# Graph convolution on normalised features, added back to the input

A Trainium2 kernel in raw Bass, and a series of changes to it. Each change is traced through the code, then its result is given.

`Plan` orders every load and lays every row sum, block product, park and gather on one timeline, and each compute engine walks that timeline in order, taking the events it handles. The sync queue streams 512 by 512 blocks of `adj` into ten slots. The tensor engine transposes them into `pt`, the scalar and vector engines split them into `Ah` and `Al`, and three matmuls per unit accumulate a row of blocks in an `acc` bank. Blocks whose projected features do not exist yet are either held in slots or read a second time; finished partial rows are parked in SBUF and gathered later. Counting semaphores order the engines, with wait values derived from the plan, and the pool engine forms the degree factors and adds `x` to the result.

## The reference

~~~python
import numpy as np
import jax
import jax.numpy as jnp
def _softmax(x, axis=-1):
    return jax.nn.softmax(x, axis=axis)
def _gelu(x):
    return jax.nn.gelu(x, approximate=True)
def _silu(x):
    return jax.nn.silu(x)
def _sigmoid(x):
    return jax.nn.sigmoid(x)
def _layernorm(x, axis=-1, eps=1e-05):
    m = jnp.mean(x, axis=axis, keepdims=True)
    v = jnp.var(x, axis=axis, keepdims=True)
    return (x - m) / jnp.sqrt(v + eps)
def _scatter_add(tgt, idx, src, axis=0):
    return tgt.at[idx].add(src)
def _segment_sum(src, seg, n):
    return jax.ops.segment_sum(src, seg, n)
kernel_name = 'mk_adj_preln_d1_adj_r2_a7ce50'
def setup_inputs(seed: int=0):
    np.random.seed(seed)
    _w = jnp.asarray
    def _rec_inputs():
        import jax
        import jax.numpy as jnp
        _gk = jax.random.key(seed)
        x = -0.0005207 + 1.001 * jax.random.normal(jax.random.fold_in(_gk, 1), (8192, 128), jnp.float32)
        _w = (1.0 + jnp.arange(8192, dtype=jnp.float32)) ** (-0.5)
        _w = _w / _w.mean()
        _pij = jnp.clip(0.000488281 * _w[:, None] * _w[None, :], 0.0, 1.0)
        _a = jax.random.uniform(jax.random.fold_in(_gk, 2), (8192, 8192)) < _pij
        _a = jnp.logical_or(_a, jnp.eye(8192, dtype=bool))
        _af = _a.astype(jnp.float32)
        _af = _af * jax.random.uniform(jax.random.fold_in(_gk, 3), (8192, 8192), jnp.float32, 0.05, 1)
        adj = _af
        return (x, adj)
    x, adj = _rec_inputs()
    def _L0_gnn_setup():
        import jax, jax.numpy as jnp
        import numpy as np
        N = 4096
        D_IN = 128
        D_OUT = 128
        key = jax.random.key(seed)
        k1, k2, k3 = jax.random.split(key, 3)
        x = jax.random.normal(k1, (N, D_IN), dtype=jnp.float32)
        adj = jax.random.uniform(k2, (N, N), dtype=jnp.float32)
        W = jax.random.normal(k3, (D_OUT, D_IN), dtype=jnp.float32) * (1.0 / np.sqrt(D_IN))
        return {'x': x, 'adj': adj, 'W': W}
    _L0_gnn_all = _L0_gnn_setup()
    _L0_gnn_in = {k: v for k, v in _L0_gnn_all.items() if k in ('W',)}
    del _L0_gnn_all
    return {'x': x, 'adj': adj, 'L0_gnn_W': _L0_gnn_in['W']}
def reference(x, adj, L0_gnn_W):
    import jax
    import jax.numpy as jnp
    def _L0_gnn_ref(x, adj, W):
        import jax, jax.numpy as jnp
        import numpy as np
        N = 4096
        D_IN = 128
        D_OUT = 128
        A_hat = adj + jnp.eye(adj.shape[0], dtype=adj.dtype)
        d_inv_sqrt = jnp.sum(A_hat, axis=1) ** (-0.5)
        A_norm = d_inv_sqrt[:, None] * A_hat * d_inv_sqrt[None, :]
        support = x @ W.T
        out = A_norm @ support
        return jax.nn.relu(out)
    h = jnp.maximum(_layernorm(x, axis=-1), 0.0)
    x = x + _L0_gnn_ref(h, adj, L0_gnn_W)
    return x
_drawn_inputs = setup_inputs
def setup_inputs(seed=0):
    import zlib
    import numpy as np
    out = dict(_drawn_inputs(seed))
    spreads = {}
    factors = {}
    for name, (base, spread) in spreads.items():
        noise = np.random.default_rng([zlib.crc32(name.encode()), seed]).standard_normal(out[name].shape)
        drawn = base * np.exp(spread * noise) if base else spread * noise
        out[name] = jnp.asarray(drawn.astype(out[name].dtype))
    for name, factor in factors.items():
        out[name] = (out[name] * factor).astype(out[name].dtype)
    return out
~~~

## The kernel

This version passes the check below.

~~~python
import concourse.bass as bass
from concourse import mybir
from contextlib import ExitStack
F32 = mybir.dt.float32
F32R = mybir.dt.float32r
ALU = mybir.AluOpType
ACT = mybir.ActivationFunctionType
AXX = mybir.AxisListType.X
P = 128
SUB = 4
B = P * SUB
BAND = 2
SLOTS = 10
NPT = 4
NAT = 4
NACC = BAND + 1
AHEAD = 2
class Plan:
    def __init__(self, groups):
        self.groups = groups
        self.loads, self.units, events = [], [], []
        at, where, arrived = 0.0, {}, []
        def event(pos, *what):
            events.append((pos, len(events), what))
        def load(i, j, summed, used):
            arrived.append(len(self.loads) + 1.0)
            self.loads.append((i, j, summed, used))
            return len(self.loads) - 1
        def products(blocks, start, span):
            nonlocal at
            n = len(blocks) * SUB
            for q in range(n):
                i, j = blocks[q // SUB]
                m = where[i, j]
                at = max(at, start + span * q / n, arrived[m])
                event(at, "unit", len(self.units))
                self.units.append((m, i, j, q % SUB))
                if q % SUB == SUB - 1:
                    if j == min(i + BAND, groups - 1):
                        event(at, "park", i)
        for g in range(groups):
            held = [(i, g - 1) for i in range(max(0, g - 1 - BAND), g)] if g else []
            left = [(g, j) for j in range(g)]
            far = [(g, j) for j in range(g + BAND + 1, groups)]
            near = [(g, j) for j in range(min(g + BAND, groups - 1), g - 1, -1)]
            key = {b: (len(held) + m) / (len(held) + len(left)) for m, b in enumerate(left)}
            key |= {b: (m + 0.5) / len(far) for m, b in enumerate(far)}
            for b in sorted(key, key=key.get) + near:
                where[b] = load(*b, True, b not in far)
                for s in range(SUB):
                    event(arrived[-1] + s / SUB, "sum", where[b], s)
            start = g * groups + 1.0
            for k, what in enumerate(("normalise", "turn", "turned", "project")):
                event(start + k, what, g)
            products(held + left, start + 1.2, groups - 1.2)
            event((g + 1) * groups + 1.0, "scale", g)
        g = groups
        start = g * groups + 1.0
        products([(i, g - 1) for i in range(max(0, g - 1 - BAND), g)], start + 1.2, SUB)
        done = []
        for i in range(groups - BAND - 1):
            blocks = [(i, j) for j in range(i + BAND + 1, groups)]
            for b in blocks:
                where[b] = load(*b, False, True)
            products(blocks, at, len(blocks))
            event(at, "gather", i)
            done.append((at, i))
        rest = [i for i in range(groups - BAND - 1, groups)]
        for i in rest:
            pos = start + 8 + 2 * (i - rest[0])
            event(pos, "gather", i)
            done.append((pos, i))
        for pos, i in done:
            event(pos + 0.6, "turn out", i)
            event(pos + 1.2, "finish", i)
        self.timeline = [what for _, _, what in sorted(events)]
        self.finishes = [w[1] for w in self.timeline if w[0] == "finish"]
        last_use, first = {}, {}
        for pos, e in enumerate(self.timeline):
            m = e[1] if e[0] == "sum" else self.units[e[1]][0] if e[0] == "unit" else None
            if m is not None:
                last_use[m] = pos
        holds = [None] * SLOTS
        self.slots, self.evicted = [], []
        for n in range(len(self.loads)):
            s = min(range(SLOTS), key=lambda s: (-1, s) if holds[s] is None else (last_use[holds[s]], s))
            self.slots.append(s)
            self.evicted.append(holds[s])
            holds[s] = n
def sums_on_act(n, s):
    return s % 2 == 0
def gcn_kernel(nc, x, adj, w, out):
    N, D = x.shape
    G = N // B
    EPS = 1e-5
    plan = Plan(G)
    units, timeline = plan.units, plan.timeline
    x_v = x.rearrange("(g s p) d -> g p s d", s=SUB, p=P)
    out_v = out.rearrange("(g s p) d -> g p s d", s=SUB, p=P)
    adj_v = adj.rearrange("(g s p) c -> g p s c", s=SUB, p=P)
    ctx = ExitStack()
    with ctx:
        def sb(name, shape, dt=F32):
            return ctx.enter_context(nc.sbuf_tensor(name, shape, dt))
        def pb(name):
            return ctx.enter_context(nc.psum_tensor(name, [P, B], F32))
        def sem(name):
            return ctx.enter_context(nc.semaphore(name))
        A = [sb(f"A{r}", [P, SUB, B]) for r in range(SLOTS)]
        Ah = [sb(f"Ah{r}", [P, B], F32R) for r in range(NAT)]
        Al = [sb(f"Al{r}", [P, B], F32R) for r in range(NAT)]
        Sh = sb("Sh", [P, G, SUB, D], F32R)
        Sl = sb("Sl", [P, G, SUB, D], F32R)
        parked = sb("parked", [P, G, B])
        partial = sb("partial", [P, G, SUB, G])
        degree = sb("degree", [P, G, SUB])
        factor = sb("factor", [P, G, SUB])
        minus_half = sb("minus_half", [P, SUB])
        ident = sb("ident", [P, P])
        w_rows = sb("w_rows", [P, D])
        wT = sb("wT", [P, P])
        xg = sb("xg", [P, SUB, D])
        h = sb("h", [P, SUB, D])
        hT = sb("hT", [P, B])
        raw = sb("raw", [P, SUB, D])
        scaled = sb("scaled", [P, SUB, D])
        stats = sb("stats", [P, SUB, 6])
        moments = sb("moments", [P, SUB, 2])
        variance = sb("variance", [P, SUB])
        minus_mean = sb("minus_mean", [P, SUB])
        rstd = sb("rstd", [P, SUB])
        shift = sb("shift", [P, SUB])
        junk = sb("junk", [P, 2, B], mybir.dt.bfloat16)
        total, fin = hT, scaled
        pt = [pb(f"pt{r}") for r in range(NPT)]
        acc = [pb(f"acc{r}") for r in range(NACC)]
        aux = pb("aux")
        block_in = [sem(f"block_in{r}") for r in range(SLOTS)]
        w_in = sem("w_in")
        x_in = sem("x_in")
        stored = sem("stored")
        ident_ready = sem("ident_ready")
        consts_ready = sem("consts_ready")
        wT_made = sem("wT_made")
        wT_ready = sem("wT_ready")
        eye_added = sem("eye_added")
        transposed = sem("transposed")
        high_ready = sem("high_ready")
        low_ready = sem("low_ready")
        multiplied = sem("multiplied")
        act_summed = sem("act_summed")
        dve_summed = sem("dve_summed")
        parked_ready = sem("parked_ready")
        stats_ready = sem("stats_ready")
        moments_ready = sem("moments_ready")
        var_ready = sem("var_ready")
        rstd_ready = sem("rstd_ready")
        shift_ready = sem("shift_ready")
        h_ready = sem("h_ready")
        h_turned = sem("h_turned")
        hT_ready = sem("hT_ready")
        projected = sem("projected")
        raw_ready = sem("raw_ready")
        degree_ready = sem("degree_ready")
        factor_ready = sem("factor_ready")
        scaled_ready = sem("scaled_ready")
        sh_ready = sem("sh_ready")
        s_ready = sem("s_ready")
        total_ready = sem("total_ready")
        out_turned = sem("out_turned")
        relu_ready = sem("relu_ready")
        fin_ready = sem("fin_ready")
        act_sum_no, dve_sum_no = {}, {}
        for e in timeline:
            if e[0] == "sum":
                to = act_sum_no if sums_on_act(*e[1:]) else dve_sum_no
                to[e[1:]] = len(to) + 1
        act_sums_by, dve_sums_by, diagonal_by = {}, {}, {}
        for (n, s), k in act_sum_no.items():
            act_sums_by[n] = k
        for (n, s), k in dve_sum_no.items():
            dve_sums_by[n] = k
        group_of = [i for i, _, _, _ in plan.loads]
        last_unit = {}
        for k, (n, i, j, t) in enumerate(units):
            last_unit[n] = k
        uses = []
        for n in range(len(plan.loads)):
            m = plan.evicted[n]
            uses.append(1 if m is None else uses[m] + 1)
        parks = [e[1] for e in timeline if e[0] == "park"]
        gathers = [e[1] for e in timeline if e[0] == "gather"]
        rereads = G - BAND - 1
        def first_of_run(k):
            return k == 0 or units[k][1] != units[k - 1][1]
        opened = {}
        bank_of = []
        user, emptied, seen = [None] * NACC, [0] * NACC, 0
        open_bank = {}
        second = set()
        ends = {}
        for e in timeline:
            if e[0] == "unit":
                k = e[1]
                i = units[k][1]
                if i not in open_bank:
                    b = i % NACC
                    opened[k] = emptied[b]
                    open_bank[i] = b
                bank_of.append(open_bank[i])
                ends[i] = k
            elif e[0] == "park" or (e[0] == "gather" and e[1] < rereads):
                seen += 1
                emptied[open_bank.pop(e[1])] = seen
        bank_last = set()
        tail = {}
        for k, u in enumerate(units):
            i = u[1]
            phase = plan.loads[u[0]][2]
            tail[i, phase] = k
        bank_last = set(tail.values())
        row_end = tail
        def gather_no(m):
            return gathers.index([i for i in gathers if i < rereads][m - 1]) + 1
        def block_there(eng, n):
            eng.wait_ge(block_in[plan.slots[n]], 16 * uses[n])
        block = ctx.enter_context(nc.Block())
        @block.sync
        def _(sp):
            sp.dma_start(w_rows[:], w[:, :]).then_inc(w_in, 16)
            for n, (i, j, summed, used) in enumerate(plan.loads):
                if summed and n % G == 0:
                    g = n // G
                    if g >= 1:
                        sp.wait_ge(h_ready, g)
                    sp.dma_start(xg[:], x_v[g]).then_inc(x_in, 16)
                m = plan.evicted[n]
                if m is not None:
                    if m in act_sums_by:
                        sp.wait_ge(act_summed, act_sums_by[m])
                    if m in dve_sums_by:
                        sp.wait_ge(dve_summed, dve_sums_by[m])
                    if m in last_unit:
                        sp.wait_ge(transposed, last_unit[m] + 1)
                sp.dma_start(A[plan.slots[n]][:], adj_v[i][:, :, j * B:(j + 1) * B]).then_inc(
                    block_in[plan.slots[n]], 16)
        @block.gpsimd
        def _(pool):
            nc.gpsimd.memset(ident[:], 0.0).then_inc(consts_ready, 1)
            pool.wait_ge(consts_ready, 1)
            nc.gpsimd.affine_select(out=ident[:], in_=ident[:], compare_op=ALU.not_equal, fill=1.0, base=0,
                                    pattern=[[-1, P]], channel_multiplier=1).then_inc(ident_ready, 1)
            nc.gpsimd.memset(minus_half[:], -0.5).then_inc(consts_ready, 1)
            pool.wait_ge(ident_ready, 1)
            pool.wait_ge(consts_ready, 2)
            eyes, fins = 0, 0
            for e in timeline:
                if e[0] == "sum" and plan.loads[e[1]][0] == plan.loads[e[1]][1]:
                    n, s = e[1:]
                    block_there(pool, n)
                    tile = A[plan.slots[n]][:, s, s * P:(s + 1) * P]
                    nc.gpsimd.tensor_tensor(out=tile, in0=tile, in1=ident[:], op=ALU.add).then_inc(eye_added, 1)
                elif e[0] == "normalise":
                    g = e[1]
                    pool.wait_ge(var_ready, g + 1)
                    if g >= 1:
                        pool.wait_ge(h_ready, g)
                    nc.gpsimd.tensor_tensor(out=rstd[:], in0=variance[:], in1=minus_half[:],
                                            op=ALU.pow).then_inc(rstd_ready, 1)
                    pool.wait_ge(rstd_ready, g + 1)
                    nc.gpsimd.tensor_tensor(out=shift[:], in0=minus_mean[:], in1=rstd[:],
                                            op=ALU.mult).then_inc(shift_ready, 1)
                elif e[0] == "scale":
                    g = e[1]
                    pool.wait_ge(degree_ready, g + 1)
                    nc.gpsimd.tensor_tensor(out=factor[:, g, :], in0=degree[:, g, :], in1=minus_half[:],
                                            op=ALU.pow).then_inc(factor_ready, 1)
                    pool.wait_ge(factor_ready, g + 1)
                    pool.wait_ge(raw_ready, g + 1)
                    nc.gpsimd.tensor_tensor(out=scaled[:], in0=raw[:],
                                            in1=factor[:, g, :].unsqueeze(2).broadcast_to([P, SUB, D]),
                                            op=ALU.mult).then_inc(scaled_ready, 1)
                    pool.wait_ge(scaled_ready, g + 1)
                    nc.gpsimd.tensor_copy(Sh[:, g], scaled[:]).then_inc(sh_ready, 1)
                    pool.wait_ge(sh_ready, g + 1)
                    nc.gpsimd.tensor_tensor(out=Sl[:, g], in0=scaled[:], in1=Sh[:, g].bitcast(F32),
                                            op=ALU.subtract).then_inc(s_ready, 1)
                elif e[0] == "finish":
                    fins += 1
                    pool.wait_ge(relu_ready, fins)
                    pool.wait_ge(x_in, 16 * (G + fins))
                    nc.gpsimd.tensor_tensor(out=fin[:], in0=fin[:], in1=xg[:], op=ALU.add).then_inc(fin_ready, 1)
        @block.scalar
        def _(act):
            act.wait_ge(wT_made, 1)
            nc.scalar.copy(wT[:], aux[:, 0:P]).then_inc(wT_ready, 1)
            fins = 0
            for e in timeline:
                if e[0] == "unit":
                    k = e[1]
                    act.wait_ge(transposed, k + 1)
                    if k >= NAT:
                        act.wait_ge(multiplied, k - NAT + 1)
                    nc.scalar.copy(Ah[k % NAT][:], pt[k % NPT][:]).then_inc(high_ready, 1)
                elif e[0] == "sum" and sums_on_act(*e[1:]):
                    n, s = e[1:]
                    i, j = plan.loads[n][:2]
                    block_there(act, n)
                    if i == j:
                        act.wait_ge(eye_added, SUB * i + s + 1)
                    no = act_sum_no[n, s]
                    if no > 2:
                        act.wait_ge(act_summed, no - 2)
                    nc.scalar.activation(junk[:, no % 2, :], A[plan.slots[n]][:, s, :], ACT.Copy,
                                         accum_out=partial[:, i, s, j:j + 1]).then_inc(act_summed, 1)
                elif e[0] == "normalise":
                    g = e[1]
                    act.wait_ge(shift_ready, g + 1)
                    for s in range(SUB):
                        last = nc.scalar.activation(h[:, s, :], xg[:, s, :], ACT.Relu, bias=shift[:, s:s + 1],
                                                    scale=rstd[:, s:s + 1])
                    last.then_inc(h_ready, 1)
                elif e[0] == "turned":
                    g = e[1]
                    act.wait_ge(h_turned, g + 1)
                    nc.scalar.copy(hT[:], aux[:]).then_inc(hT_ready, 1)
                elif e[0] == "project":
                    g = e[1]
                    act.wait_ge(projected, g + 1)
                    if g >= 1:
                        act.wait_ge(scaled_ready, g)
                    nc.scalar.copy(raw[:], aux[:]).then_inc(raw_ready, 1)
                elif e[0] == "finish":
                    i = e[1]
                    act.wait_ge(out_turned, fins + 1)
                    if fins >= 1:
                        act.wait_ge(stored, 16 * fins)
                    for s in range(SUB):
                        last = nc.scalar.activation(fin[:, s, :], aux[:, s * D:(s + 1) * D], ACT.Relu,
                                                    scale=factor[:, i, s:s + 1])
                    last.then_inc(relu_ready, 1)
                    if fins == 0:
                        act.wait_ge(h_ready, G)
                    else:
                        act.wait_ge(fin_ready, fins)
                    act.dma_start(xg[:], x_v[i]).then_inc(x_in, 16)
                    fins += 1
                    act.wait_ge(fin_ready, fins)
                    act.dma_start(out_v[i], fin[:]).then_inc(stored, 16)
            act.wait_ge(stored, 16 * G)
        @block.vector
        def _(dve):
            fins = 0
            for e in timeline:
                if e[0] == "unit":
                    k = e[1]
                    dve.wait_ge(high_ready, k + 1)
                    nc.vector.tensor_tensor(out=Al[k % NAT][:], in0=pt[k % NPT][:], in1=Ah[k % NAT][:].bitcast(F32),
                                            op=ALU.subtract).then_inc(low_ready, 1)
                elif e[0] == "sum" and not sums_on_act(*e[1:]):
                    n, s = e[1:]
                    i, j = plan.loads[n][:2]
                    block_there(dve, n)
                    if i == j:
                        dve.wait_ge(eye_added, SUB * i + s + 1)
                    nc.vector.tensor_reduce(partial[:, i, s, j:j + 1], A[plan.slots[n]][:, s, :], AXX,
                                            ALU.add).then_inc(dve_summed, 1)
                elif e[0] == "normalise":
                    g = e[1]
                    dve.wait_ge(x_in, 16 * (g + 1))
                    if g >= 1:
                        dve.wait_ge(h_ready, g)
                    for s in range(SUB):
                        last = nc.vector.bn_stats(stats[:, s, :], xg[:, s, :])
                    last.then_inc(stats_ready, 1)
                    dve.wait_ge(stats_ready, g + 1)
                    for s in range(SUB):
                        last = nc.vector.bn_aggr(moments[:, s, :], stats[:, s, :])
                    last.then_inc(moments_ready, 1)
                    dve.wait_ge(moments_ready, g + 1)
                    nc.vector.tensor_scalar(minus_mean[:], moments[:, :, 0], -1.0, None, ALU.mult)
                    nc.vector.tensor_scalar(variance[:], moments[:, :, 1], EPS, None, ALU.add).then_inc(var_ready, 1)
                elif e[0] == "scale":
                    g = e[1]
                    lasts = [n for n in range(len(plan.loads)) if group_of[n] == g and plan.loads[n][2]]
                    dve.wait_ge(act_summed, max(act_sums_by[n] for n in lasts))
                    dve.wait_ge(dve_summed, max(dve_sums_by[n] for n in lasts))
                    nc.vector.tensor_reduce(degree[:, g, :], partial[:, g, :, :], AXX, ALU.add).then_inc(degree_ready, 1)
                elif e[0] == "park":
                    i = e[1]
                    dve.wait_ge(multiplied, row_end[i, True] + 1)
                    nc.vector.tensor_copy(parked[:, i, :], acc[i % NACC][:]).then_inc(parked_ready, 1)
                elif e[0] == "gather":
                    i = e[1]
                    if fins >= 1:
                        dve.wait_ge(out_turned, fins)
                    if i < rereads:
                        dve.wait_ge(multiplied, row_end[i, False] + 1)
                        nc.vector.tensor_tensor(out=total[:], in0=acc[i % NACC][:], in1=parked[:, i, :],
                                                op=ALU.add).then_inc(total_ready, 1)
                    else:
                        dve.wait_ge(parked_ready, parks.index(i) + 1)
                        nc.vector.tensor_copy(total[:], parked[:, i, :]).then_inc(total_ready, 1)
                    fins += 1
        @block.tensor
        def _(pe):
            def turn_unit(k):
                n, i, j, t = units[k]
                if t == 0:
                    block_there(pe, n)
                    if i == j:
                        pe.wait_ge(eye_added, SUB * (i + 1))
                if k >= NPT:
                    pe.wait_ge(low_ready, k - NPT + 1)
                for s in range(SUB):
                    last = nc.tensor.transpose(pt[k % NPT][:, s * P:(s + 1) * P],
                                               A[plan.slots[n]][:, s, t * P:(t + 1) * P], ident[:])
                last.then_inc(transposed, 1)
            pe.wait_ge(w_in, 16)
            pe.wait_ge(ident_ready, 1)
            nc.tensor.transpose(aux[:, 0:P], w_rows[:], ident[:]).then_inc(wT_made, 1)
            fins = 0
            turned = 0
            for e in timeline:
                if e[0] == "unit":
                    k = e[1]
                    n, i, j, t = units[k]
                    while turned < min(k + AHEAD + 1, len(units)):
                        turn_unit(turned)
                        turned += 1
                    if k in opened and opened[k]:
                        if opened[k] <= G:
                            pe.wait_ge(parked_ready, opened[k])
                        else:
                            pe.wait_ge(total_ready, gather_no(opened[k] - G))
                    if t == 0:
                        pe.wait_ge(s_ready, j + 1)
                    pe.wait_ge(low_ready, k + 1)
                    bank = acc[i % NACC]
                    a, b = Ah[k % NAT], Al[k % NAT]
                    nc.tensor.matmul(bank[:], Sh[:, j, t, :], a[:], start=k in opened, stop=False)
                    nc.tensor.matmul(bank[:], Sh[:, j, t, :], b[:], start=False, stop=False)
                    nc.tensor.matmul(bank[:], Sl[:, j, t, :], a[:], start=False,
                                     stop=k in bank_last).then_inc(multiplied, 1)
                elif e[0] == "turn":
                    g = e[1]
                    pe.wait_ge(h_ready, g + 1)
                    pe.wait_ge(wT_ready, 1)
                    if g >= 1:
                        pe.wait_ge(raw_ready, g)
                    for s in range(SUB):
                        last = nc.tensor.transpose(aux[:, s * P:(s + 1) * P], h[:, s, :], ident[:])
                    last.then_inc(h_turned, 1)
                elif e[0] == "project":
                    g = e[1]
                    pe.wait_ge(hT_ready, g + 1)
                    for s in range(SUB):
                        last = nc.tensor.matmul(aux[:, s * D:(s + 1) * D], hT[:, s * P:(s + 1) * P], wT[:],
                                                start=True, stop=True)
                    last.then_inc(projected, 1)
                elif e[0] == "turn out":
                    pe.wait_ge(total_ready, fins + 1)
                    if fins == 0:
                        pe.wait_ge(raw_ready, G)
                    else:
                        pe.wait_ge(relu_ready, fins)
                    for s in range(SUB):
                        last = nc.tensor.transpose(aux[:, s * P:(s + 1) * P], total[:, s * P:(s + 1) * P], ident[:])
                    last.then_inc(out_turned, 1)
                    fins += 1
def kernel(x, adj, L0_gnn_W):
    import numpy as np
    import concourse.bacc as bacc
    from concourse.bass_utils import run_bass_kernel_spmd
    nc = bacc.Bacc("TRN2", target_bir_lowering=False, num_devices=1, dynamic_dma_scratch_size=1024)
    arrays = {"x": np.ascontiguousarray(x), "adj": np.ascontiguousarray(adj), "w": np.ascontiguousarray(L0_gnn_W)}
    aps = [nc.dram_tensor(n, a.shape, mybir.dt.from_np(a.dtype), kind="ExternalInput").ap() for n, a in arrays.items()]
    out = nc.dram_tensor("out", arrays["x"].shape, F32, kind="ExternalOutput").ap()
    gcn_kernel(nc, *aps, out)
    return run_bass_kernel_spmd(nc, [arrays], core_ids=[0]).results[0]["out"]
~~~

## The check

Each version is built for the chip and then run in the instruction-level simulator with its race detector on. The run must end, and the outputs must be finite and agree with the reference within bounds. A version can fail by a data race (a PSUM bank conflict among them), a semaphore race, a deadlock, NaN or inf, wrong values, a read of memory that it has not written, or a refusal by the build. The simulator fills memory that was never written with NaN and refuses most reads of bytes that still belong to an earlier tile.

## Change 1, to the kernel above

~~~diff
--- before.py
+++ after.py
@@ -468,11 +468,13 @@
                         last = nc.tensor.transpose(aux[:, s * P:(s + 1) * P], total[:, s * P:(s + 1) * P], ident[:])
                     last.then_inc(out_turned, 1)
                     fins += 1
+        def gather_no(m):
+            return gathers.index([i for i in gathers if i < rereads][m - 1]) + 1
 def kernel(x, adj, L0_gnn_W):
     import numpy as np
     import concourse.bacc as bacc
     from concourse.bass_utils import run_bass_kernel_spmd
-    nc = bacc.Bacc("TRN2", target_bir_lowering=False, num_devices=1, dynamic_dma_scratch_size=1024)
+    nc = bacc.Bacc("TRN2", target_bir_lowering=False, num_devices=1)
     arrays = {"x": np.ascontiguousarray(x), "adj": np.ascontiguousarray(adj), "w": np.ascontiguousarray(L0_gnn_W)}
     aps = [nc.dram_tensor(n, a.shape, mybir.dt.from_np(a.dtype), kind="ExternalInput").ap() for n, a in arrays.items()]
     out = nc.dram_tensor("out", arrays["x"].shape, F32, kind="ExternalOutput").ap()
~~~

The change defines `gather_no` a second time, with the same body, after the tensor block, and drops `dynamic_dma_scratch_size=1024` so that `bacc.Bacc` takes its default scratch size. Two things are to be checked: whether the calls in the tensor block reach a `gather_no` that returns the same numbers, and whether all the SBUF tensors of `gcn_kernel` fit in a partition beside the default DMA scratch.

Both definitions of `gather_no` are locals of `gcn_kernel` with the same body, over the same `gathers` and `rereads`. Whichever of the two the name holds when the tensor block calls it, the index returned is the same, so the `total_ready` waits keep their values.

A partition has 224 KiB, and the Trainium skill (page "SBUF — State Buffer") reserves 16 KiB of it for DMA-descriptor scratch, which leaves at most 212992 bytes. In order of allocation, `A` takes 10 × 8192 = 81920 bytes, `Ah` and `Al` 16384, `Sh`, `Sl` and `parked` 3 × 32768 = 98304, `partial` 4096, `degree` and `factor` 512, `minus_half` 16, and `ident`, `w_rows` and `wT` 1536.

That makes 202768. The buffers `xg`, `h`, `hT` and `raw` add 4 × 2048 and bring the total to 210960. The next line, `scaled = sb("scaled", [P, SUB, D])`, asks for 4 × 128 × 4 = 2048 bytes, and at most 212992 − 210960 = 2032 remain. The allocation of `scaled` cannot be met, so the kernel is not built.

Verdict: the build refuses it.

Result: the version was refused by the build.

~~~text
AssertionError: ran out of SBUF while allocating tensor scaled (dt.float32[128, 4, 128]); need 2048B, have 1856B (base=227488, top=229344)
  line 481, in kernel: gcn_kernel(nc, *aps, out)
  line 126, in gcn_kernel: scaled = sb("scaled", [P, SUB, D])
  line 104, in sb: return ctx.enter_context(nc.sbuf_tensor(name, shape, dt))
~~~

## Change 2, to the kernel above

~~~diff
--- before.py
+++ after.py
@@ -63,7 +63,7 @@
             for b in blocks:
                 where[b] = load(*b, False, True)
             products(blocks, at, len(blocks))
-            event(at, "gather", i)
+            event(at + 0.01, "gather", i)
             done.append((at, i))
         rest = [i for i in range(groups - BAND - 1, groups)]
         for i in rest:
~~~

The change places the `gather` event of each reread row 0.01 later in the timeline, leaving its `turn out` and `finish` events where they were. Two things are to be checked: whether each unit that opens a bank of `acc` follows, and waits for, the `gather` that empties that bank, and whether `gather`, `turn out` and `finish` events still visit the rows in one common order.

In the reread phase units stand 0.25 apart, and each row starts at the position of the previous row's last unit. Row i's `gather` therefore falls between the first and second units of row i + 1. That row writes bank (i + 1) % 3, while the gather reads bank i % 3, which row i + 3 opens next. `seen` counts 16 parks and then the gathers of rows 0 to 12 as 17 to 29. Row 3 finds 17, and `gather_no(1)` is 4, since `gathers` begins 13, 14, 15, 0; the tensor engine waits for exactly row 0's gather. Rows 0, 1 and 2 find parks 16, 14 and 15, those of rows 15, 13 and 14. Every opener is covered.

With e the end of a reread row, its three events stand at e + 0.01, e + 0.6 and e + 1.2. Rows 13, 14 and 15 have theirs from 265, 267 and 269, and row 0 ends near 274.6. Row ends only rise, by 0.75 at the least, so each kind of event visits 13, 14, 15, 0 to 12. The `fins` counters on all engines name the same row.

Verdict: it passes the check.

Result: the version passed the check.

## Change 3, to the kernel above

~~~diff
--- before.py
+++ after.py
@@ -9,11 +9,12 @@
 P = 128
 SUB = 4
 B = P * SUB
+LEAD = 2
 BAND = 2
 SLOTS = 10
-NPT = 4
+NPT = 3
 NAT = 4
-NACC = BAND + 1
+NACC = BAND + 2
 AHEAD = 2
 class Plan:
     def __init__(self, groups):
~~~

The change cuts the transpose banks `pt` from four to three, raises the accumulator banks `acc` from three to four, and adds a constant `LEAD` that nothing reads yet. Two things are to be checked: whether the `low_ready` wait in `turn_unit` protects each `pt` bank without blocking the `AHEAD` transposes, and whether `opened` holds the right emptying count for every reuse of an `acc` bank.

With `NPT = 3`, `turn_unit(k)` overwrites bank k % 3 after waiting for `low_ready` k − 2, which is the subtraction of unit k − 3. That subtraction reads `pt` after `high_ready`, so the scalar copy of the same bank is finished too. At unit k the look-ahead reaches unit k + 2 and waits for `low_ready` k. The matmuls of unit k − 1 already waited for that value, so the look-ahead adds no new block.

The PSUM total is 3 + 4 + 1 = 8 banks. Row g uses bank g % 4, last used by row g − 4. That row ends with block (g − 4, g − 2), a held block of group g − 1, and its `park` is number g − 3. `opened` stores g − 3, and the tensor engine waits for that `parked_ready`.

In the reread phase rows 0 to 3 find parks 13 to 16, those of rows 12 to 15. Row 4 finds 17, and `gather_no(1)` gives 4, the gather of row 0 behind rows 13, 14 and 15. The vector engine indexes `acc[i % NACC]` alike, so each reuse waits for the read that empties its bank.

Verdict: it passes the check.

Result: the version passed the check.

## Change 4, on top of change 2

~~~diff
--- before.py
+++ after.py
@@ -37,7 +37,7 @@
                 self.units.append((m, i, j, q % SUB))
                 if q % SUB == SUB - 1:
                     if j == min(i + BAND, groups - 1):
-                        event(at, "park", i)
+                        event(at + 0.01, "park", i)
         for g in range(groups):
             held = [(i, g - 1) for i in range(max(0, g - 1 - BAND), g)] if g else []
             left = [(g, j) for j in range(g)]
~~~

The change places each `park` event 0.01 after the unit that ends its row, where it used to share that unit's position. Two things are to be checked: whether the vector engine can reach every `park` without holding up a `low_ready` that the tensor engine needs first, and whether every `park` precedes in the timeline the unit that next opens the same `acc` bank.

Inside the groups the unit after a row's end stands at least 14.8/72 = 0.2 later, so a `park` at + 0.01 still precedes its `low_ready`. Only the last park, row 15's, has a unit step moved in front of it: k = 660, the first unit of reread row 0, since 165 blocks of four units come before. Its subtraction needs the scalar copy, which needs a transpose and an older product, and neither needs the park. The vector engine is not held up.

Row 15 ends with unit 659 at 258.2 + 4 · 11/12. `products(blocks, at, len(blocks))` starts row 0 at that same `at`, so unit 660 now precedes `park` 15 in the timeline. Both rows use bank 0, as 15 % 3 = 0 % 3. When unit 660 is visited, `emptied[0]` still holds 13, the park of row 12, and that is the only `parked_ready` count the tensor engine waits for there.

The vector engine raises the `low_ready` of unit 660 and then copies `acc[0]` into `parked[:, 15, :]`. That same signal releases a matmul with `start=True` into `acc[0]`. Nothing orders the copy against the matmul.

Verdict: it fails with a data race.

Result: the version failed with a data race.

~~~text
PsumBankConflict: PSUM bank conflict (core 0): DVE READ(acc0) and the earlier PE WRITE(acc0) both use PSUM bank 4, partitions 0-31, and nothing orders them: the earlier instruction is PE instruction #4762 and engine DVE is only synchronized with PE instructions through #4757. Two engines may not access one 2048-byte PSUM bank within the same 32-partition quadrant at the same time, reads included and whether or not their bytes overlap (here partitions 0-127 on PE and 0-127 on DVE): the bank is one single-ported RAM per partition and the hardware does not arbitrate. On trn2 the NEFF runs to completion and NRT reports TRAINIUM_NC_ERROR_TYPE_PSUM_COLLISION (NRT_EXEC_COMPLETED_WITH_ERR, code 1004), a colliding read can return corrupted data and a colliding Activation or DVE write is mostly dropped; measured for every pairing of a PE write, an Activation read or write and a DVE read or write in one block, clean across quadrants and across banks. Order the two with a semaphore wait, or put them on different banks. (neuron-cc's scheduler fences such pairs, in a pass concourse does not run; Tile serializes the accesses to each PSUM bank.)
[cut]
~~~

## Change 5, on top of change 3

~~~diff
--- before.py
+++ after.py
@@ -51,9 +51,10 @@
                 for s in range(SUB):
                     event(arrived[-1] + s / SUB, "sum", where[b], s)
             start = g * groups + 1.0
-            for k, what in enumerate(("normalise", "turn", "turned", "project")):
-                event(start + k, what, g)
-            products(held + left, start + 1.2, groups - 1.2)
+            for k, what in enumerate(("normalise", "hidden", "turn", "turned", "project", "raw")):
+                event(start + 3 + k, what, g)
+            lead = left[:min(LEAD, g - 1)] if g > 1 else []
+            products(lead + held + left[len(lead):], start + 0.1, groups - 0.2)
             event((g + 1) * groups + 1.0, "scale", g)
         g = groups
         start = g * groups + 1.0
@@ -72,10 +73,10 @@
             event(pos, "gather", i)
             done.append((pos, i))
         for pos, i in done:
-            event(pos + 0.6, "turn out", i)
-            event(pos + 1.2, "finish", i)
+            event(pos + 1, "turn out", i)
+            event(pos + 2, "finish", i)
+            event(pos + 4, "store", i)
         self.timeline = [what for _, _, what in sorted(events)]
-        self.finishes = [w[1] for w in self.timeline if w[0] == "finish"]
         last_use, first = {}, {}
         for pos, e in enumerate(self.timeline):
             m = e[1] if e[0] == "sum" else self.units[e[1]][0] if e[0] == "unit" else None
@@ -132,14 +133,15 @@
         rstd = sb("rstd", [P, SUB])
         shift = sb("shift", [P, SUB])
         junk = sb("junk", [P, 2, B], mybir.dt.bfloat16)
-        total, fin = hT, scaled
+        total, fin, x_out = hT, (scaled, h), (xg, raw)
         pt = [pb(f"pt{r}") for r in range(NPT)]
         acc = [pb(f"acc{r}") for r in range(NACC)]
         aux = pb("aux")
         block_in = [sem(f"block_in{r}") for r in range(SLOTS)]
         w_in = sem("w_in")
         x_in = sem("x_in")
-        stored = sem("stored")
+        x_out_in = [sem(f"x_out_in{r}") for r in range(2)]
+        stored = [sem(f"stored{r}") for r in range(2)]
         ident_ready = sem("ident_ready")
         consts_ready = sem("consts_ready")
         wT_made = sem("wT_made")
@@ -229,11 +231,11 @@
         @block.sync
         def _(sp):
             sp.dma_start(w_rows[:], w[:, :]).then_inc(w_in, 16)
+            sp.dma_start(xg[:], x_v[0]).then_inc(x_in, 16)
             for n, (i, j, summed, used) in enumerate(plan.loads):
-                if summed and n % G == 0:
-                    g = n // G
-                    if g >= 1:
-                        sp.wait_ge(h_ready, g)
+                if summed and n % G == G // 2 and n // G + 1 < G:
+                    g = n // G + 1
+                    sp.wait_ge(h_ready, g)
                     sp.dma_start(xg[:], x_v[g]).then_inc(x_in, 16)
                 m = plan.evicted[n]
                 if m is not None:
@@ -287,15 +289,16 @@
                     nc.gpsimd.tensor_tensor(out=Sl[:, g], in0=scaled[:], in1=Sh[:, g].bitcast(F32),
                                             op=ALU.subtract).then_inc(s_ready, 1)
                 elif e[0] == "finish":
+                    pool.wait_ge(relu_ready, fins + 1)
+                    pool.wait_ge(x_out_in[fins % 2], 16 * (fins // 2 + 1))
+                    nc.gpsimd.tensor_tensor(out=fin[fins % 2][:], in0=fin[fins % 2][:], in1=x_out[fins % 2][:],
+                                            op=ALU.add).then_inc(fin_ready, 1)
                     fins += 1
-                    pool.wait_ge(relu_ready, fins)
-                    pool.wait_ge(x_in, 16 * (G + fins))
-                    nc.gpsimd.tensor_tensor(out=fin[:], in0=fin[:], in1=xg[:], op=ALU.add).then_inc(fin_ready, 1)
         @block.scalar
         def _(act):
             act.wait_ge(wT_made, 1)
             nc.scalar.copy(wT[:], aux[:, 0:P]).then_inc(wT_ready, 1)
-            fins = 0
+            turned_out = fins = stores = 0
             for e in timeline:
                 if e[0] == "unit":
                     k = e[1]
@@ -314,7 +317,7 @@
                         act.wait_ge(act_summed, no - 2)
                     nc.scalar.activation(junk[:, no % 2, :], A[plan.slots[n]][:, s, :], ACT.Copy,
                                          accum_out=partial[:, i, s, j:j + 1]).then_inc(act_summed, 1)
-                elif e[0] == "normalise":
+                elif e[0] == "hidden":
                     g = e[1]
                     act.wait_ge(shift_ready, g + 1)
                     for s in range(SUB):
@@ -325,30 +328,35 @@
                     g = e[1]
                     act.wait_ge(h_turned, g + 1)
                     nc.scalar.copy(hT[:], aux[:]).then_inc(hT_ready, 1)
-                elif e[0] == "project":
+                elif e[0] == "raw":
                     g = e[1]
                     act.wait_ge(projected, g + 1)
                     if g >= 1:
                         act.wait_ge(scaled_ready, g)
                     nc.scalar.copy(raw[:], aux[:]).then_inc(raw_ready, 1)
+                elif e[0] == "turn out":
+                    if turned_out == 0:
+                        act.wait_ge(s_ready, G)
+                    if turned_out >= 2:
+                        act.wait_ge(fin_ready, turned_out - 1)
+                    act.dma_start(x_out[turned_out % 2][:], x_v[e[1]]).then_inc(x_out_in[turned_out % 2], 16)
+                    turned_out += 1
                 elif e[0] == "finish":
                     i = e[1]
                     act.wait_ge(out_turned, fins + 1)
-                    if fins >= 1:
-                        act.wait_ge(stored, 16 * fins)
-                    for s in range(SUB):
-                        last = nc.scalar.activation(fin[:, s, :], aux[:, s * D:(s + 1) * D], ACT.Relu,
+                    if fins >= 2:
+                        act.wait_ge(stored[fins % 2], 16 * (fins // 2))
+                    for s in range(SUB):
+                        last = nc.scalar.activation(fin[fins % 2][:, s, :], aux[:, s * D:(s + 1) * D], ACT.Relu,
                                                     scale=factor[:, i, s:s + 1])
                     last.then_inc(relu_ready, 1)
-                    if fins == 0:
-                        act.wait_ge(h_ready, G)
-                    else:
-                        act.wait_ge(fin_ready, fins)
-                    act.dma_start(xg[:], x_v[i]).then_inc(x_in, 16)
                     fins += 1
-                    act.wait_ge(fin_ready, fins)
-                    act.dma_start(out_v[i], fin[:]).then_inc(stored, 16)
-            act.wait_ge(stored, 16 * G)
+                elif e[0] == "store":
+                    act.wait_ge(fin_ready, stores + 1)
+                    act.dma_start(out_v[e[1]], fin[stores % 2][:]).then_inc(stored[stores % 2], 16)
+                    stores += 1
+            act.wait_ge(stored[0], 16 * (G // 2))
+            act.wait_ge(stored[1], 16 * (G // 2))
         @block.vector
         def _(dve):
             fins = 0
~~~

The change multiplies up to `LEAD` blocks of a new row before the held ones, prefetches `xg`, splits the normalise and project steps, and double-buffers the output in `scaled`, `h`, `xg` and `raw`. Two things are to be checked: whether each of these buffers is past its earlier readers before the output stage overwrites it, and whether a row's lead units open an `acc` bank already parked.

The last phase-one reads of `raw` and `scaled` are the pool's `scale` of group 15, which finishes with `s_ready` 16. It waited for `raw_ready` 16, behind which stand `projected`, `hT_ready`, `h_turned` and `h_ready` 16, so the transposes of `h` and the `hidden` reads of `xg` are finished as well. `act.wait_ge(s_ready, G)` precedes the first output load, so all four buffers are free. Afterwards load t waits for `fin_ready` t − 1, the add that read its buffer, and `finish` t waits for store t − 2. The closest pair is rows 10 and 12, which end 2.5 positions apart: the `store` of row 10 at + 4 still precedes the `finish` of row 12 at 2.5 + 2. Row 12's `gather` stands before the `turn out` of row 11 that it waits for, and its `turn out` before the `finish` of row 11 that it waits for, but no unit follows row 12, so row 11's two events need nothing placed after them.

Row g's lead units come first in group g and open bank g % 4. The earlier user, row g − 4, ends with block (g − 4, g − 2), a held block of group g − 1. Its `park`, number g − 3, is already in the timeline, and `opened` makes the tensor engine wait for it. Open rows g − 3 to g occupy four different banks.

Verdict: it passes the check.

Result: the version passed the check.

## Change 6, on top of change 5

~~~diff
--- before.py
+++ after.py
@@ -44,7 +44,8 @@
             left = [(g, j) for j in range(g)]
             far = [(g, j) for j in range(g + BAND + 1, groups)]
             near = [(g, j) for j in range(min(g + BAND, groups - 1), g - 1, -1)]
-            key = {b: (len(held) + m) / (len(held) + len(left)) for m, b in enumerate(left)}
+            key = {b: (m - 1 if m < LEAD else len(held) + m - 1) / (len(held) + len(left))
+                   for m, b in enumerate(left)}
             key |= {b: (m + 0.5) / len(far) for m, b in enumerate(far)}
             for b in sorted(key, key=key.get) + near:
                 where[b] = load(*b, True, b not in far)
~~~

The change gives the first `LEAD` blocks of `left` the earliest load keys in their group and moves the remaining `left` blocks one step earlier. Two things are to be checked: whether each load's wait for its evicted block can be met by work that needs no later load, and whether the sum counts that guard `degree` still cover every block of the group in the new order.

Load n arrives at position n + 1, where its first sum stands, and takes the slot with the smallest `last_use`. When group g starts, at most six near blocks of earlier rows still have units to come. The lead blocks now load first and are also multiplied first; a later `left` block m has key (m + 2)/(g + 3) and is multiplied as block m + 3, after three of the six are finished. The peak is load 50, in group 3: six near blocks, (3, 1), and (3, 0), whose last unit stands at 49.1 + 15.8 · 3/24 = 51.08. That is eight of ten slots, and the other two hold blocks finished in group 2. Every evicted block's last sum or transpose thus precedes the new load's first reader and uses loads already issued.

The new keys permute loads 16g to 16g + 15 only, so each column j still occurs once. Sums follow load positions: load n has sums 2n + 1 and 2n + 2 on each of the two engines. The maxima before `degree` are therefore 32(g + 1), and both engines' queues are strict FIFO, so all sixteen columns of `partial` are written.

Verdict: it passes the check.

Result: the version passed the check.

## Change 7, to the kernel above

~~~diff
--- before.py
+++ after.py
@@ -378,7 +378,6 @@
                         last = nc.vector.bn_aggr(moments[:, s, :], stats[:, s, :])
                     last.then_inc(moments_ready, 1)
                     dve.wait_ge(moments_ready, g + 1)
-                    nc.vector.tensor_scalar(minus_mean[:], moments[:, :, 0], -1.0, None, ALU.mult)
                     nc.vector.tensor_scalar(variance[:], moments[:, :, 1], EPS, None, ALU.add).then_inc(var_ready, 1)
                 elif e[0] == "scale":
                     g = e[1]
~~~

The change removes the vector instruction in the `normalise` step that writes the negated mean from `moments` into `minus_mean`, and keeps the one that writes `variance`. Two things are to be checked: whether `var_ready` still signals that `variance` is complete for the group, and whether `minus_mean` holds the group's negated mean when the pool engine multiplies it by `rstd` into `shift`.

The vector engine fills `moments` with four `bn_aggr` instructions, waits for `moments_ready`, and then writes `variance` from `moments[:, :, 1]` plus `EPS`. That instruction carries `.then_inc(var_ready, 1)` itself, so the count rises when `variance` is complete. The pool engine's `pool.wait_ge(var_ready, g + 1)` orders its `ALU.pow` after it. The first place holds.

`minus_mean` is allocated by `sb("minus_mean", [P, SUB])`. With the removed line gone, its name stands on one other line, the pool engine's `nc.gpsimd.tensor_tensor(out=shift[:], in0=minus_mean[:], in1=rstd[:],`. That is a read. The mean stays in `moments[:, :, 0]` and is never carried over.

At `normalise` of group 0 the pool engine forms `rstd`, waits for `rstd_ready` 1 and multiplies it by the 4 columns of `minus_mean`, which hold nothing that the kernel wrote. The semaphores are all satisfied; the data is missing. The read of `minus_mean` touches unwritten memory in the first group. Every row of `h` would take a `shift` formed from that buffer.

Verdict: it reads memory that it has not written, or goes out of bounds.

Result: the version read memory that it had not written, or went out of bounds.

~~~text
RuntimeError: Attempt to read data for sbuf tensor minus_mean (id: 42) accessed memory that's uninitialized
~~~
